# A change to a kernel

A Trainium2 kernel in raw Bass. Each change is traced through the code before it is run; then its result is given, and at the end why.

## The inputs

The reference program's inputs, by name, type and shape:

~~~text
x: float32 [8, 512, 32, 32]
L0_conv_gn_w: float32 [512]
L0_conv_gn_b: float32 [512]
L0_conv_qkv_w: float32 [1536, 512]
L0_conv_qkv_b: float32 [1536]
L0_conv_proj_w: float32 [512, 512]
L0_conv_proj_b: float32 [512]
L1_conv_w_qkv: float32 [1536, 512]
L1_conv_w_dw: float32 [1536, 1, 5, 5]
L1_conv_w_pw: float32 [192, 8, 8]
L1_conv_w_proj: float32 [512, 1024]
L1_conv_bn_gamma: float32 [512]
L1_conv_bn_beta: float32 [512]
~~~

## The kernel

This version passes the check below. Parts that the changes do not touch are left out, as marked.

~~~python
import numpy as np
import concourse.bass as bass
from concourse import mybir
from contextlib import ExitStack
FP32 = mybir.dt.float32
BF16 = mybir.dt.bfloat16
FP16 = mybir.dt.float16
ALU = mybir.AluOpType
ACT = mybir.ActivationFunctionType
AX = mybir.AxisListType
P = 128
B, C, SIDE = 8, 512, 32
N = SIDE * SIDE
HALF = 512
CT = C // P
NB = N // P
# ... lines 17 to 22 left out
HPT = P // D1
PAD = SIDE + 4
TAPS = 25
BAND = 68
TABLE = 32 * 5 * BAND
W_SCALE = 256.0
ATT_EPS = 1e-15
BN_EPS = 1e-5
VK = P + HPT
class Chain:
    def __init__(self, eng, sem, base, per):
        self.eng, self.sem, self.base, self.per, self.n = eng, sem, base, per, 0
# ... lines 35 to 37 left out
    def wait(self, but=0):
# ... lines 39 to 41 left out
def norm_and_qkv(nc, io, keep):
    UNITS = 12
    SLOTS = 3
    STAGES = 4
    with ExitStack() as ctx:
        sb = lambda name, shape, dt=FP32: ctx.enter_context(nc.sbuf_tensor(name, shape, dt))
        sem = lambda name: ctx.enter_context(nc.semaphore(name))
# ... lines 49 to 67 left out
        gstd = sb("group_std", [P, CT])
        scale = [sb(f"gn_scale{i}", [P, CT]) for i in range(2)]
        shift = [sb(f"gn_shift{i}", [P, CT]) for i in range(2)]
# ... lines 71 to 81 stand in the diff
        x_in = [sem(f"b_x_in{i}") for i in range(2)]
        gn_stats = sem("b_gn_stats")
        gn_groups = sem("b_gn_groups")
# ... lines 85 to 105 left out
        with nc.Block() as block:
            @block.sync
            def _(sp):
# ... lines 109 to 118 left out
                sp.dma_start(dw[:], io["w_dw"]).then_inc(dw_in, 16)
                def body(b, par, nxt, after):
                    for u in range(UNITS):
                        if u < 8:
                            sp.wait_ge(qk_evac, 8 * b + u + 1)
                            dst = io["qk_scr"][bass.ds(b, 1), u].rearrange("a p n -> p (a n)")
                        else:
                            sp.wait_ge(v_evac, 4 * b + u - 8 + 1 + 4)
                            j = 2 * (u - 8)
                            dst = io["v_scr"][bass.ds(b, 1), :, j:j + 2, :].rearrange("a p j n -> p (a j n)")
                        sp.dma_start(dst, stage[u % STAGES][:]).then_inc(stored[u % STAGES], 16)
# ... lines 130 to 133 left out
            def _(pe):
# ... lines 135 to 140 left out
                def body(b, par, nxt, after):
                    pe.wait_ge(h_ready, CT * (b + 1))
                    for u in range(UNITS):
# ... lines 144 to 151 left out
                        slot = ps[u % SLOTS]
# ... lines 153 to 169 left out
            def _(act):
# ... lines 171 to 184 left out
                def upper(c):
                    part = slice(c * C, (c + 1) * C)
# ... lines 187 to 209 left out
            def _(dve):
# ... lines 211 to 240 left out
                def affine(b, par, ch):
# ... lines 242 to 249 left out
                    nc.vector.tensor_tensor(shift[par][:], gn_b[:], sq[:], ALU.subtract).then_inc(gn_affine, 1)
                def lower(c):
                    part = slice(c * C, (c + 1) * C)
                    dve.wait_ge(w_high, 2 * c + 2)
                    nc.vector.tensor_tensor(wl[:, :, part], w[:, :, part], wh[:, :, part], ALU.subtract).then_inc(w_split, 1)
# ... lines 255 to 263 left out
                def body(b, par, nxt, after):
# ... lines 265 to 267 left out
                    for u in range(UNITS):
# ... lines 269 to 271 left out
                        else:
# ... lines 273 to 275 left out
                            nc.vector.scalar_tensor_tensor(
                                out=st[:].rearrange("p (a n) -> p a n", a=2), in0=ps[u % SLOTS][:], scalar=1.0 / W_SCALE,
                                in1=v_bias[:].unsqueeze(1).broadcast_to([P, 2, C]), op0=ALU.mult,
                                op1=ALU.add).then_inc(v_evac, 1)
# ... lines 280 to 292 left out
            def _(pool):
                def refill(b, par):
                    pool.wait_ge(h_ready, CT * (b - 1))
                    pool.dma_start(xs[par][:], io["x"][bass.ds(b, 1)].rearrange("a (t p) n -> p (a t) n", p=P)
                                   ).then_inc(x_in[par], 16)
                def split(b, par):
                    for t in range(CT):
                        pool.wait_ge(h_made, CT * b + t + 1)
                        nc.gpsimd.tensor_tensor(hl[par][:, t, :], h32[t % 2][:], hh[par][:, t, :],
# ... lines 302 to 322 stand in the diff
                def body(b, par, nxt, after):
                    if nxt:
                        split(b + 1, 1 - par)
# ... lines 326 to 332 stand in the diff
        own = sb("own_extremes", [P, 6])
        allx = sb("all_extremes", [P, 6])
# ... lines 335 to 340 left out
        with nc.Block() as block:
            @block.gpsimd
            def _(pool):
                pool.wait_ge(asked, 1)
                nc.gpsimd.partition_all_reduce(allx[:], own[:], P, bass.bass_isa.ReduceOp.max).then_inc(reduced, 1)
# ... lines 346 to 365 left out
def attention0(nc, io, keep):
# ... lines 367 to 373 left out
    with ExitStack() as ctx:
        sb = lambda name, shape, dt=FP32: ctx.enter_context(nc.sbuf_tensor(name, shape, dt))
        sem = lambda name: ctx.enter_context(nc.semaphore(name))
# ... lines 377 to 390 left out
        part = [sb(f"max_parts{i}", [P, NB, 2]) for i in range(2)]
# ... lines 392 to 401 left out
        ps_x = [ctx.enter_context(nc.psum_tensor(f"ps_x{i}", [P, 2, HALF], FP32)) for i in range(2)]
# ... lines 403 to 420 left out
        x_ready = sem("c_x_ready")
# ... lines 422 to 451 left out
        def xpos(b, key, first=False):
# ... lines 453 to 455 left out
        def xnum(b, key, first=False):
# ... lines 457 to 473 left out
        def flat(t):
            return t.rearrange("p a n -> p (a n)")
        def upper(t, i):
            return t[:].bitcast(BF16)[:, 2 * i * P + 1:2 * (i + 1) * P:2]
        with nc.Block() as block:
# ... lines 479 to 512 left out
            def _(sp):
# ... lines 514 to 529 left out
                def store(b, m):
                    sp.wait_ge(res_done, 8 * b + m + 1)
                    for name, src in (("x1_scr", ys), ("x1_high", xh), ("x1_low", xl)):
                        dst = io[name][bass.ds(b, 1), :, m // 2, (m % 2) * HALF:(m % 2 + 1) * HALF]
# ... lines 534 to 562 left out
            def _(pe):
# ... lines 564 to 631 left out
                def body(b, par, first, last):
                    for h in range(HEADS0):
# ... lines 634 to 640 left out
                        for j in range(NB):
# ... lines 642 to 650 left out
                            for key in after(h, j, first, last):
                                n, slot = xnum(b, key, first), xslot(b, key, first)
# ... lines 653 to 665 left out
            def _(act):
                def scale_pair(g, m):
                    buf = (qf, kf)[m]
                    act.wait_ge(q_in, 32 * (g + 1))
                    nc.scalar.activation(buf[:, 0:N], buf[:, 0:N], ACT.Identity, bias=magic[:, 0:1],
                                         scale=keep["qinv"][:, m:m + 1]).then_inc(q_scaled, 1)
                def clear_rows(h):
                    act.dma_start(qa[(h + 3) % 4][D0:D0 + MROWS, :], zero_rows[0:MROWS, :]).then_inc(rows_cleared[h % 4], 16)
                def integers(h, m, g):
                    src, dst = ((qf, qa), (kf, ka))[m]
# ... lines 676 to 683 left out
                def evac_turn(hp, par, n, slot):
                    act.wait_ge(x_ready, n + 1)
                    nc.scalar.activation(oc[par][:, hp, :], flat(slot[:]), ACT.Copy,
                                         scale=keep["qscale"][:, 2:3]).then_inc(x_evac, 1)
# ... lines 688 to 704 left out
                def body(b, par, first, last):
                    for h in range(HEADS0):
                        for j in range(NB):
# ... lines 708 to 713 left out
                            nc.scalar.activation(ex[j][:], flat(xslot(b, key, first)[:]), ACT.Exp,
                                                 scale=keep["score_scale"][:]).then_inc(x_evac, 1)
# ... lines 716 to 721 left out
                            for key in after(h, j, first, last):
                                n, slot = xnum(b, key, first), xslot(b, key, first)
# ... lines 724 to 738 left out
            def _(dve):
# ... lines 740 to 745 left out
                def quantise_v(b, par, stage, i, used):
                    rows = slice(2 * i, 2 * i + 2)
# ... lines 748 to 850 left out
def linear_attention(nc, io, keep):
    UN = 12
# ... lines 853 to 859 stand in the diff
        sem = lambda name: ctx.enter_context(nc.semaphore(name))
        w32 = sb("w_qkv1", [P, CT, P])
        wh = [sb(f"w_qkv1_high{i}", [P, CT, P], FP16) for i in range(2)]
        wl = [sb(f"w_qkv1_low{i}", [P, CT, P], FP16) for i in range(2)]
        pwb = sb("w_pointwise_blocks", [P, UN, P])
        mask = sb("head_mask", [P, VK])
# ... lines 866 to 879 stand in the diff
        aT = [sb(f"att_t{i}", [P, NB, P]) for i in range(2)]
        pwc = aT[0][:, 0, 0:UN * D1].rearrange("p (u d) -> p u d", d=D1)
        turned_mask = aT[0][:, 1, 0:HPT]
        ah = [sb(f"att_high_stage{i}", [P, N], FP16) for i in range(2)]
        al = [sb(f"att_low_stage{i}", [P, N], FP16) for i in range(2)]
        ps_x = [ctx.enter_context(nc.psum_tensor(f"ps1_x{i}", [P, 2, HALF], FP32)) for i in range(RING)]
        ps_y = ctx.enter_context(nc.psum_tensor("ps1_y", [P, HALF], FP32))
        ps_kv = ctx.enter_context(nc.psum_tensor("ps1_kv", [P, HALF], FP32))
# ... lines 888 to 894 left out
        tap_in = [sem(f"d_tap_in{i}") for i in range(TBUF)]
        tap_cut = sem("d_tap_cut")
        x_ready = sem("d_x_ready")
        act_evac = sem("d_act_evac")
        dve_evac = sem("d_dve_evac")
        high_made = sem("d_high_made")
# ... lines 901 to 908 stand in the diff
        def step(u, b):
            j, kind = u // 3, u % 3
            seq = [("qkv", u, b)] if u < UN and b < B else []
            if u < UN and kind != Q and b > 0:
                seq.append(("turn", u, b - 1))
            if u < UN and kind == V and b > 1:
                seq.append(("prod", 0, j, b - 2))
# ... lines 916 to 925 left out
            if u > 0 and kind == K and b > 1:
                seq.append(("back", 1, j - 1, b - 2))
            return [k for k in seq if not (k[0] == "turn" and k[2] >= B)]
        def stages():
            for u in range(UN + 1):
                for b in range(B + 2):
                    yield from step(u, b)
# ... lines 933 to 940 stand in the diff
                prod_no[key] = len(prod_no)
# ... lines 942 to 951 stand in the diff
                back_no[key] = len(back_no)
        slot = lambda key: ps_x[ring[key] % RING]
        out_keys, back_keys = list(out_no), list(back_no)
        wp32, wph, wpl = projection_weights(keep)
        def flat(t):
            return t.rearrange("p a n -> p (a n)")
        def pixels(t):
            return t.rearrange("p (y x) -> p y x", x=SIDE)
        with nc.Block() as block:
            @block.gpsimd
            def _(pool):
# ... lines 963 to 979 stand in the diff
                    pool.wait_ge(dve_evac, dve_no[key] + 1)
                    pool.dma_start(io["att_high"][b, :, half * HT + j, :], ah[n % 2][:]).then_inc(a_stored[n % 2], 16)
                    pool.dma_start(io["att_low"][b, :, half * HT + j, :], al[n % 2][:]).then_inc(a_stored[n % 2], 16)
                pool.wait_ge(blocks, 1)
                for c in range(TBUF):
                    clear_edges(c)
                for u in range(UN + 1):
                    for b in range(B + 2):
                        for key in step(u, b):
                            if key[0] == "turn" and key[1] % 3 == K:
                                store_k(0, key[1] // 3, key[2])
                            elif key[0] == "point" and key[1] % 3 == K:
# ... lines 992 to 1000 stand in the diff
            @block.sync
            def _(sp):
# ... lines 1003 to 1006 left out
                def load_x1(u, b):
                    m = B * u + b
                    if m >= 2:
                        sp.wait_ge(x_ready, ring["qkv", (m - 2) // B, (m - 2) % B] + 1)
                    sp.dma_start(xh[m % 2], io["x1_high"][b]).then_inc(x1_in[m % 2], 16)
                    sp.dma_start(xl[m % 2], io["x1_low"][b]).then_inc(x1_in[m % 2], 16)
                def load_k(half, j, b):
                    n = prod_no["prod", half, j, b]
# ... lines 1015 to 1030 stand in the diff
                sp.dma_start(mask[:], io["head_mask"]).then_inc(consts_in, 16)
                load_x1(0, 1)
                for q in range(8):
                    h, l, g = q // 4, q // 2 % 2, q % 2
                    dst = slice(32 * (2 * h + l) + 16 * g, 32 * (2 * h + l) + 16 * g + 16)
                    src = slice(32 * (2 * g + l) + 16 * h, 32 * (2 * g + l) + 16 * h + 16)
                    sp.dma_start(pwc[dst], io["w_pw"][src]).then_inc(consts_in, 16)
                    sp.dma_start(turned_mask[dst], io["head_mask"][src, P:VK]).then_inc(consts_in, 16)
                for c in range(TBUF):
                    load_taps(c)
                for u in range(UN):
                    if u + 1 < UN:
                        load_w(u + 1)
                    for b in range(B):
# ... lines 1045 to 1047 left out
                        if u % 3 == V:
                            load_k(0, u // 3, b)
                        elif u % 3 == Q:
                            load_k(1, u // 3, b)
                    if u == UN - 1:
                        sp.wait_ge(x_ready, ring["qkv", u, B - 1] + 1)
# ... lines 1054 to 1062 stand in the diff
                def free_slot(key):
# ... lines 1064 to 1072 stand in the diff
                    m = B * u + b
                    free_slot(key)
                    if b == 0:
# ... lines 1076 to 1083 left out
                    last.then_inc(x_ready, 1)
                def turn(u, b):
# ... lines 1086 to 1089 left out
                    pe.wait_ge(act_evac, act_no["qkv", u, b] + 1)
                    for i in range(NB):
                        last = nc.tensor.transpose(slot(key)[:, i // 4, (i % 4) * P:(i % 4 + 1) * P],
                                                   raw[b % 2][:, i * P:(i + 1) * P], ident[:])
# ... lines 1094 to 1116 stand in the diff
                    free_slot(key)
                    pe.wait_ge(cv_made, B * u + b + 1)
                    if u == 0 and b == 0:
                        pe.wait_ge(blocks, 1)
                    src = cv[b % 2]
                    if u % 3 == Q:
                        for half in range(2):
                            last = nc.tensor.matmul(slot(key)[:, half, :], pwb[:, u, :], src[:, half * HALF:(half + 1) * HALF],
                                                    start=True, stop=True)
                    else:
                        for i in range(NB):
                            last = nc.tensor.matmul(slot(key)[:, i // 4, (i % 4) * P:(i % 4 + 1) * P], src[:, i * P:(i + 1) * P],
                                                    pwb[:, u, :], start=True, stop=True)
                    last.then_inc(x_ready, 1)
# ... lines 1131 to 1142 stand in the diff
                    free_slot(key)
                    if out_no[key] > 0:
                        pe.wait_ge(dve_evac, dve_no[out_keys[out_no[key] - 1]] + 1)
                    pe.wait_ge(act_evac, act_no[("point", 3 * j + 2, b) if half else ("qkv", 3 * j + 2, b)] + 1)
                    pe.wait_ge(kv_masked, prod_no["prod", half, j, b] + 1)
                    for i in range(NB):
                        dst = slot(key)[:, i // 3, (i % 3) * VK:(i % 3 + 1) * VK] if i < 6 else ps_y[:, (i - 6) * VK:(i - 5) * VK]
                        last = nc.tensor.matmul(dst, qs[out_no[key] % 2][:, i * P:(i + 1) * P], kv[:, half, b, :],
                                                start=True, stop=True)
                    last.then_inc(x_ready, 1)
                def turn_back(half, j, b):
                    key = ("back", half, j, b)
                    free_slot(key)
                    pe.wait_ge(dve_evac, dve_no["out", half, j, b] + 1)
# ... lines 1157 to 1159 left out
                    last.then_inc(x_ready, 1)
# ... lines 1161 to 1169 left out
            def _(act):
                def weights(u):
                    act.wait_ge(w_in, 16 * (u + 1))
                    nc.scalar.activation(w32[:], w32[:], ACT.Copy, scale=W_SCALE).then_inc(w_scaled, 1)
                    act.wait_ge(w_scaled, 2 * u + 1)
                    if u >= 2:
                        act.wait_ge(x_ready, ring["qkv", u - 2, B - 1] + 1)
                    nc.scalar.activation(wh[u % 2][:], w32[:], ACT.Copy).then_inc(w_scaled, 1)
                def qkv(u, b):
                    key = ("qkv", u, b)
                    act.wait_ge(x_ready, ring[key] + 1)
                    m = B * u + b
                    if m >= 2:
                        act.wait_ge(img_made, m - 1)
# ... lines 1184 to 1191 stand in the diff
                        last = nc.scalar.activation(qs[n % 2][:], flat(slot(key)[:]), ACT.Relu, scale=1.0 / W_SCALE)
# ... lines 1193 to 1207 stand in the diff
                    nc.scalar.activation(qs[n % 2][:], flat(slot(key)[:]), ACT.Relu).then_inc(act_evac, 1)
                def high(half, j, b):
                    key = ("back", half, j, b)
                    n = back_no[key]
                    act.wait_ge(x_ready, ring[key] + 1)
                    if n >= 2:
                        act.wait_ge(a_stored[n % 2], 32 * (n // 2))
                    nc.scalar.activation(ah[n % 2][:], flat(slot(key)[:]), ACT.Copy).then_inc(high_made, 1)
                def convolved(u, c):
                    key = ("conv", u, c)
# ... lines 1218 to 1225 stand in the diff
                        act.wait_ge(keep["wp_in"], 32)
                        nc.scalar.activation(wp32[i], wp32[i], ACT.Copy, scale=W_SCALE).then_inc(keep["wp_scaled"], 1)
                    else:
                        act.wait_ge(keep["wp_scaled"], 2)
                        nc.scalar.activation(wph[:, CT * i:CT * (i + 1), :], wp32[i], ACT.Copy).then_inc(keep["wp_scaled"], 1)
                weights(0)
                act.wait_ge(cleared, 1)
                for u in range(UN + 1):
# ... lines 1234 to 1252 left out
                    if u < UN:
                        for c in range(CHUNKS):
                            convolved(u, c)
                            if u == UN - 1 and 1 <= c <= 4:
                                projection(c)
            @block.vector
            def _(dve):
                ch = Chain(dve, chain, 0, 0)
                def weights(u):
# ... lines 1262 to 1281 stand in the diff
                    nc.vector.tensor_tensor(kv[:, half, b, :], ps_kv[:, 0:VK], mask[:], ALU.mult).then_inc(kv_masked, 1)
                def divide(half, j, b):
                    key = ("out", half, j, b)
                    n = out_no[key]
                    dve.wait_ge(x_ready, ring[key] + 1)
                    parts = [(0, 3, slot(key)[:, 0, 0:3 * VK]), (3, 6, slot(key)[:, 1, 0:3 * VK]), (6, 8, ps_y[:, 0:2 * VK])]
# ... lines 1288 to 1294 left out
                    if n >= 2:
                        dve.wait_ge(x_ready, ring[back_keys[n - 2]] + 1)
# ... lines 1297 to 1301 left out
                    last.then_inc(dve_evac, 1)
                def low(half, j, b):
# ... lines 1304 to 1306 left out
                    nc.vector.tensor_tensor(al[n % 2][:], flat(slot(key)[:]), ah[n % 2][:], ALU.subtract).then_inc(dve_evac, 1)
# ... lines 1308 to 1319 left out
                for u in range(UN + 1):
                    for b in range(B + 2):
# ... lines 1322 to 1325 left out
                        elif u > 0 and b < B:
                            by_channel(u - 1, b)
                        for key in step(u, b):
                            if key[0] == "qkv":
# ... lines 1330 to 1341 stand in the diff
                            dve.wait_ge(keep["wp_scaled"], 3 + i)
                            nc.vector.tensor_tensor(wpl[:, part, :], wp32[i], wph[:, part, :], ALU.subtract).then_inc(keep["wp_split"], 1)
def project_and_normalise(nc, io, keep):
    BANKS = 8
    ITEMS = 2 * B
    XT = 3
    KT = 2 * CT
    CP = CT // 2
    with ExitStack() as ctx:
        sb = lambda name, shape, dt=FP32: ctx.enter_context(nc.sbuf_tensor(name, shape, dt))
        sem = lambda name: ctx.enter_context(nc.semaphore(name))
# ... lines 1353 to 1356 left out
        ring = [sb(f"x1_in{i}", [P, CP, N])[:] for i in range(XT - 2)] + [t.rearrange("p (a t) o -> p a (t o)", a=2) for t in w32]
# ... lines 1358 to 1363 left out
        scale = sb("bn_scale", [P, CT])
        shift = sb("bn_shift", [P, CT])
        ps = [ctx.enter_context(nc.psum_tensor(f"ps_y{i}", [P, HALF], FP32)) for i in range(BANKS)]
# ... lines 1367 to 1382 left out
        with nc.Block() as block:
            @block.sync
            def _(sp):
                def load_att(k):
# ... lines 1387 to 1389 left out
                    part = slice((i % 2) * HALF, (i % 2 + 1) * HALF)
                    sp.dma_start(ah[k % 2][:], io["att_high"][i // 2, :, :, part]).then_inc(att_in[k % 2], 16)
                    sp.dma_start(al[k % 2][:], io["att_low"][i // 2, :, :, part]).then_inc(att_in[k % 2], 16)
# ... lines 1393 to 1442 left out
            def _(dve):
# ... lines 1444 to 1447 left out
                def affine(p):
                    part = slice(CP * p, CP * (p + 1))
# ... lines 1450 to 1460 left out
                    nc.vector.tensor_tensor(shift[:, part], beta[:, part], inv[:, part], ALU.subtract).then_inc(affine_ready, 1)
                def add(p, b):
# ... lines 1463 to 1468 left out
                    for c in range(CP):
                        dve.wait_ge(scaled, CP * (B * p + b) + c + 1)
                        nc.vector.tensor_tensor(y[p][:, b, c, :], y[p][:, b, c, :], x_of(p, b)[:, c, :], ALU.add).then_inc(added, 1)
# ... lines 1472 to 1486 left out
            def _(pool):
                def store(p, b):
                    pool.wait_ge(added, CP * (B * p + b + 1))
                    dst = io["out"][b].rearrange("(t p) n -> p t n", p=P)[:, CP * p:CP * (p + 1), :]
                    pool.dma_start(dst, y[p][:, b]).then_inc(stored[b % 2], 16)
# ... lines 1492 to 1496 left out
                for b in range(B):
# ... lines 1498 to 1500 left out
                    if b + XT < B:
                        pool.dma_start(ring[b % XT], io["x1_scr"][b + XT, :, 0:CP, :]).then_inc(x_more[b % XT], 16)
# ... lines 1503 to 1505 left out
                    store(1, b)
                for i in range(2):
# ... lines 1508 to 1515 stand in the diff
        keep = {}
        sb = lambda name, shape: ctx.enter_context(nc.sbuf_tensor(name, shape, FP32))
# ... lines 1518 to 1530 left out
        keep["x_pair"] = [ctx.enter_context(nc.sbuf_tensor(f"x1_pair{i}", [P, 2, CT, N], FP16)) for i in range(2)]
        for name in ("wp_in", "wp_scaled", "wp_split"):
            keep[name] = ctx.enter_context(nc.semaphore(name))
# ... lines 1534 to 1539 left out
def kernel(x, L0_conv_gn_w, L0_conv_gn_b, L0_conv_qkv_w, L0_conv_qkv_b, L0_conv_proj_w, L0_conv_proj_b,
# ... lines 1541 to 1555 left out
    dw = head_tiles(np.asarray(L1_conv_w_dw).reshape(3 * C, TAPS)).reshape(12, P, TAPS).transpose(1, 0, 2)
# ... lines 1557 to 1571 left out
    feeds, io = {}, {}
# ... lines 1573 to 1575 left out
        io[name] = (nc.dram_tensor("in_" + name, a.shape, mybir.dt.from_np(a.dtype), kind="ExternalInput").ap())
    io["qk_scr"] = nc.dram_tensor("qk_scr", (B, 8, P, N), FP32, kind="Internal").ap()
    io["v_scr"] = nc.dram_tensor("v_scr", (B, P, NB, C), FP32, kind="Internal").ap()
# ... lines 1579 to 1586 left out
~~~

## The check

Each version is built for the chip and then run in the instruction-level simulator with its race detector on. The run must end, and the outputs must be finite and agree with the reference within bounds. A version can fail by a data race, a semaphore race, a deadlock, NaN or inf, wrong values, a read of memory that it has not written, or a refusal by the build. The simulator fills memory that was never written with NaN and refuses most reads of bytes that still belong to an earlier tile. The race detector takes semaphore waits and drains, with what follows from them, as order. Queue order serves between TensorE's matmuls and transposes, except in the row-tile case below; on another engine it does not order a compute instruction's write after an earlier compute instruction's read, whatever the distance. It also counts as data races, when nothing orders them, two engines on one PSUM bank and 32-partition quadrant, reads included; two matmuls from different row tiles of one tiling mode into one bank and quadrant; and two Pool instructions in which different Q7 cores both read or both write the same 16 partitions, the cores being counted from each operand's start partition. A wait on an engine's compute instruction covers its earlier compute instructions. Most reads of SBUF or PSUM bytes last written under another tensor's name are refused, padding included.

## Change 1, to the kernel above

~~~diff
--- before.py
+++ after.py
@@ -71,11 +71,13 @@
         ps = [ctx.enter_context(nc.psum_tensor(f"ps_qkv{i}", [P, 2, HALF], FP32)) for i in range(SLOTS)]
         ps_gn = ctx.enter_context(nc.psum_tensor("ps_gn", [P, 2 * CT], FP32))
         dw = sb("w_depthwise", [P, 12, TAPS])
-        table = sb("tap_table", [P, 12, 5, BAND])
+        dwp = [sb(f"w_depthwise_part{i}", [P, 12 * TAPS], FP16) for i in range(2)]
+        table = sb("tap_table", [P, 2, 12, 5, BAND], FP16)
         consts_in = sem("b_consts_in")
         dw_in = sem("b_dw_in")
         table_cleared = sem("b_table_cleared")
         table_filled = sem("b_table_filled")
+        dw_parts = sem("b_dw_parts")
         table_out = sem("b_table_out")
         w_in = [sem(f"b_w_in{c}") for c in range(3)]
         x_first = [sem(f"b_x_first{i}") for i in range(2)]
@@ -302,21 +304,32 @@
                                                 ALU.subtract).then_inc(h_ready, 1)
                 def fill_table():
                     pool.wait_ge(dw_in, 16)
+                    flat_dw = dw[:].rearrange("p u y -> p (u y)")
+                    nc.gpsimd.tensor_scalar(flat_dw, flat_dw, W_SCALE, None, ALU.mult).then_inc(dw_parts, 1)
+                    pool.wait_ge(dw_parts, 1)
+                    nc.gpsimd.tensor_copy(dwp[0][:], flat_dw).then_inc(dw_parts, 1)
+                    pool.wait_ge(dw_parts, 2)
+                    nc.gpsimd.tensor_tensor(dwp[1][:], flat_dw, dwp[0][:], ALU.subtract).then_inc(dw_parts, 1)
+                    pool.wait_ge(dw_parts, 3)
                     pool.wait_ge(table_cleared, 1)
-                    for g in range(4):
-                        rows = slice(32 * g, 32 * (g + 1))
-                        first = 29 + SIDE * (g % 2)
-                        for e in range(5):
-                            last = nc.gpsimd.tensor_copy(table[rows, :, :, first + e],
-                                                         dw[rows].rearrange("p u (y x) -> p u y x", x=5)[:, :, :, e])
+                    for a in range(2):
+                        for g in range(4):
+                            rows = slice(32 * g, 32 * (g + 1))
+                            first = 29 + SIDE * (g % 2)
+                            for e in range(5):
+                                last = nc.gpsimd.tensor_copy(table[rows, a, :, :, first + e],
+                                                             dwp[a][rows].rearrange("p (u y x) -> p u y x", y=5, x=5)[:, :, :, e])
                     last.then_inc(table_filled, 1)
                     pool.wait_ge(table_filled, 1)
-                    for u in range(12):
-                        pool.dma_start(io["tap_table"][u * 4 * TABLE:(u + 1) * 4 * TABLE].rearrange("(c k) -> c k", c=P),
-                                       table[:, u].rearrange("p y k -> p (y k)")).then_inc(table_out, 16)
-                    pool.dma_start(io["tap_table"][48 * TABLE:48 * TABLE + 64].rearrange("(c k) -> c k", c=4),
-                                   table[0:4, 0, 0, 0:16]).then_inc(table_out, 16)
-                nc.gpsimd.memset(table[:].rearrange("p u y k -> p (u y k)"), 0.0).then_inc(table_cleared, 1)
+                    for a in range(2):
+                        start = a * (48 * TABLE + 64)
+                        for u in range(12):
+                            dst = io["tap_table"][start + u * 4 * TABLE:start + (u + 1) * 4 * TABLE]
+                            pool.dma_start(dst.rearrange("(c k) -> c k", c=P),
+                                           table[:, a, u].rearrange("p y k -> p (y k)")).then_inc(table_out, 16)
+                        pool.dma_start(io["tap_table"][start + 48 * TABLE:start + 48 * TABLE + 64].rearrange("(c k) -> c k", c=4),
+                                       table[0:4, a, 0, 0, 0:16]).then_inc(table_out, 16)
+                nc.gpsimd.memset(table[:].rearrange("p a u y k -> p (a u y k)"), 0.0).then_inc(table_cleared, 1)
                 split(0, 0)
                 refill(2, 0)
                 fill_table()
@@ -326,7 +339,7 @@
                     if after:
                         refill(b + 3, 1 - par)
                 pairs(pool, body, loops=2)
-                pool.wait_ge(table_out, 13 * 16)
+                pool.wait_ge(table_out, 26 * 16)
 def quant_params(nc, io, keep):
     with ExitStack() as ctx:
         sb = lambda name, shape, dt=FP32: ctx.enter_context(nc.sbuf_tensor(name, shape, dt))
@@ -853,7 +866,8 @@
     HT = 4
     K, V, Q = range(3)
     RING = 3
-    CHUNKS = 8
+    CHUNKS = 16
+    BANDS = CHUNKS // 2
     TBUF = 3
     with ExitStack() as ctx:
         sb = lambda name, shape, dt=FP32: ctx.enter_context(nc.sbuf_tensor(name, shape, dt))
@@ -866,14 +880,16 @@
         ident = sb("ident1", [P, P])
         xh, xl = [[t[:, i] for t in keep["x_pair"]] for i in range(2)]
         raw = [sb(f"qkv1_{i}", [P, N]) for i in range(2)]
-        img = sb("rows_of_x", [P, SIDE, B, PAD])
-        tap = [sb(f"tap_band{i}", [P, 2, 2 * 5 * BAND]) for i in range(TBUF)]
-        inside = sb("band_inside", [P, 4])
+        rh = [sb(f"qkv1_high{i}", [P, N], FP16) for i in range(2)]
+        rl = sb("qkv1_low", [P, N], FP16)
+        img = sb("rows_of_x", [P, SIDE, 2 * B, PAD], FP16)
+        tap = [sb(f"tap_band{i}", [P, 2, 2, 2 * 5 * BAND], FP16) for i in range(TBUF)]
+        inside = sb("band_inside", [P, 4], FP16)
         cx = sb("conv_of_x", [P, 2, 16, B * SIDE])
         cv = [sb(f"conv{i}", [P, N]) for i in range(2)]
-        kT = [sb(f"k_relu_t{i}", [P, NB, P]) for i in range(2)]
-        kTl = [sb(f"k_relu_t_back{i}", [P, NB, P]) for i in range(2)]
-        vT = [sb(f"v_t{i}", [P, NB, VK]) for i in range(2)]
+        kT = sb("k_relu_t", [P, 2, N], FP16)
+        kTl = [sb(f"k_relu_t_back{i}", [P, 2, NB, P], FP16) for i in range(2)]
+        vT = [sb(f"v_t{i}", [P, 2, NB, VK], FP16) for i in range(2)]
         kv = sb("kv", [P, 2, B, VK])
         qs = [sb(f"q_relu{i}", [P, N]) for i in range(2)]
         den = sb("den", [P, NB, HPT])
@@ -901,8 +917,11 @@
         img_made = sem("d_img_made")
         cv_made = sem("d_cv_made")
         kv_ready = sem("d_kv_ready")
+        kv_high = sem("d_kv_high")
         kv_masked = sem("d_kv_masked")
-        k_stored = [sem(f"d_k_stored{i}") for i in range(2)]
+        k_stored = sem("d_k_stored")
+        raw_high = sem("d_raw_high")
+        conv_low = sem("d_conv_low")
         k_back = [sem(f"d_k_back{i}") for i in range(2)]
         a_stored = [sem(f"d_a_stored{i}") for i in range(2)]
         chain = sem("d_chain")
@@ -933,8 +952,12 @@
                 if u < UN:
                     for c in range(CHUNKS):
                         yield ("conv", u, c)
-        DVE_KINDS = ("out", "back")
-        ring, act_no, dve_no, prod_no, out_no, back_no = {}, {}, {}, {}, {}, {}
+        DVE_KINDS = ("out", "back", "conv", "qkv")
+        def halved(key):
+            return key[0] in ("turn", "point") and key[1] % 3 != Q
+        def by_dve(key):
+            return key[0] in DVE_KINDS or halved(key)
+        ring, act_no, dve_no, prod_no, out_no, back_no, half_no = {}, {}, {}, {}, {}, {}, {}
         held = []
         for key in stages():
             if key[0] == "prod":
@@ -942,10 +965,12 @@
                 continue
             ring[key] = len(ring)
             held.append(key)
-            if key[0] in DVE_KINDS:
+            if by_dve(key):
                 dve_no[key] = len(dve_no)
-            else:
+            if key[0] == "qkv" or not by_dve(key):
                 act_no[key] = len(act_no)
+            if halved(key):
+                half_no[key] = len(half_no)
             if key[0] == "out":
                 out_no[key] = len(out_no)
             if key[0] == "back":
@@ -963,17 +988,18 @@
                 for lo, hi in ((0, 2), (PAD - 2, PAD)):
                     nc.gpsimd.memset(img[:, :, :, lo:hi].rearrange("p c b y -> p (c b) y"), 0.0)
                 for i in range(2):
-                    last = nc.gpsimd.memset(vT[i][:].rearrange("p a b -> p (a b)"), 1.0)
+                    nc.gpsimd.memset(vT[i][:, 0].rearrange("p a b -> p (a b)"), 1.0)
+                    last = nc.gpsimd.memset(vT[i][:, 1].rearrange("p a b -> p (a b)"), 0.0)
                 last.then_inc(cleared, 1)
                 def clear_edges(m):
-                    pool.wait_ge(tap_in[m % TBUF], 64 * (m // TBUF + 1))
-                    edges = tap[m % TBUF][:].rearrange("p h (t k) -> p (h t) k", k=BAND)[:, :, SIDE - 2:SIDE + 2]
-                    nc.gpsimd.tensor_tensor(edges, edges, inside[:].unsqueeze(1).broadcast_to([P, 20, 4]),
+                    pool.wait_ge(tap_in[m % TBUF], 128 * (m // TBUF + 1))
+                    edges = tap[m % TBUF][:].rearrange("p a h (t k) -> p (a h t) k", k=BAND)[:, :, SIDE - 2:SIDE + 2]
+                    nc.gpsimd.tensor_tensor(edges, edges, inside[:].unsqueeze(1).broadcast_to([P, 40, 4]),
                                             ALU.mult).then_inc(tap_cut, 1)
                 def store_k(half, j, b):
                     n = 16 * j + 8 * half + b
-                    pool.wait_ge(act_evac, act_no[("point", 3 * j, b) if half else ("turn", 3 * j, b)] + 1)
-                    pool.dma_start(io["k_scr"][half, j, b], kT[n % 2][:].rearrange("p i c -> p (i c)")).then_inc(k_stored[n % 2], 16)
+                    pool.wait_ge(dve_evac, dve_no[("point", 3 * j, b) if half else ("turn", 3 * j, b)] + 1)
+                    pool.dma_start(io["k_scr"][half, j, b], kT[:].rearrange("p i c -> p (i c)")).then_inc(k_stored, 16)
                 def store_att(half, j, b):
                     key = ("back", half, j, b)
                     n = back_no[key]
@@ -992,9 +1018,9 @@
                                 store_k(1, key[1] // 3, key[2])
                             elif key[0] == "back":
                                 store_att(*key[1:])
-                    for c in range(CHUNKS):
-                        m = CHUNKS * u + c + TBUF
-                        if m < CHUNKS * UN:
+                    for c in range(BANDS):
+                        m = BANDS * u + c + TBUF
+                        if m < BANDS * UN:
                             clear_edges(m)
                 for i in range(2):
                     pool.wait_ge(a_stored[i], 32 * len(back_keys) // 2)
@@ -1015,16 +1041,17 @@
                     if n >= 2:
                         sp.wait_ge(kv_ready, n - 1)
                     kept = 16 * j + 8 * half + b
-                    sp.wait_ge(k_stored[kept % 2], 16 * (kept // 2 + 1))
-                    sp.dma_start(kTl[n % 2][:].rearrange("p i c -> p (i c)"), io["k_scr"][half, j, b]).then_inc(k_back[n % 2], 16)
+                    sp.wait_ge(k_stored, 16 * (kept + 1))
+                    sp.dma_start(kTl[n % 2][:].rearrange("p a i c -> p (a i c)"), io["k_scr"][half, j, b]).then_inc(k_back[n % 2], 16)
                 def load_taps(m):
                     if m >= TBUF:
-                        sp.wait_ge(x_ready, ring["conv", (m - TBUF) // CHUNKS, (m - TBUF) % CHUNKS] + 1)
-                    c = m % CHUNKS
-                    for g in range(4):
-                        src = bass.AP(io["tap_table"].tensor, (m // CHUNKS * 4 + g) * TABLE + c * 10 * BAND,
-                                      [[1, 32], [TABLE // 2, 2], [1, 10 * BAND]])
-                        sp.dma_start(tap[m % TBUF][32 * g:32 * (g + 1)], src).then_inc(tap_in[m % TBUF], 16)
+                        sp.wait_ge(x_ready, ring["conv", (m - TBUF) // BANDS, 2 * ((m - TBUF) % BANDS) + 1] + 1)
+                    c = m % BANDS
+                    for a in range(2):
+                        for g in range(4):
+                            first = a * (48 * TABLE + 64) + (m // BANDS * 4 + g) * TABLE + c * 10 * BAND
+                            src = bass.AP(io["tap_table"].tensor, first, [[1, 32], [TABLE // 2, 2], [1, 10 * BAND]])
+                            sp.dma_start(tap[m % TBUF][32 * g:32 * (g + 1), a], src).then_inc(tap_in[m % TBUF], 16)
                 load_w(0)
                 load_x1(0, 0)
                 sp.dma_start(ident[:], io["ident"]).then_inc(consts_in, 16)
@@ -1054,9 +1081,9 @@
                         src = io["w_proj1"].rearrange("(a t p) o -> a p t o", p=P, a=2)
                         for i in range(2):
                             sp.dma_start(wp32[i], src[i]).then_inc(keep["wp_in"], 16)
-                    for c in range(CHUNKS):
-                        m = CHUNKS * u + c + TBUF
-                        if m < CHUNKS * UN:
+                    for c in range(BANDS):
+                        m = BANDS * u + c + TBUF
+                        if m < BANDS * UN:
                             load_taps(m)
             @block.tensor
             def _(pe):
@@ -1064,9 +1091,9 @@
                     n = ring[key] - RING
                     if n >= 0:
                         former = held[n]
-                        if former[0] in DVE_KINDS:
+                        if former in dve_no:
                             pe.wait_ge(dve_evac, dve_no[former] + 1)
-                        else:
+                        if former in act_no:
                             pe.wait_ge(act_evac, act_no[former] + 1)
                 def qkv(u, b):
                     key = ("qkv", u, b)
@@ -1094,23 +1121,23 @@
                     last.then_inc(x_ready, 1)
                 def conv(u, c):
                     key = ("conv", u, c)
-                    m = CHUNKS * u + c
+                    m = BANDS * u + c // 2
                     free_slot(key)
                     if c == 0:
                         pe.wait_ge(img_made, B * (u + 1))
                     if u == 0 and c == 0:
                         pe.wait_ge(cleared, 1)
                     pe.wait_ge(tap_cut, m + 1)
-                    bands = tap[m % TBUF][:].rearrange("p h (t k) -> p h t k", k=BAND)
-                    for il in range(2):
-                        for dy in range(5):
+                    bands = tap[m % TBUF][:].rearrange("p a h (t k) -> p a h t k", k=BAND)
+                    for dy in range(5):
+                        for part in ((0, 1) if dy == 0 else (1, 0)):
                             for g in range(2):
                                 for h in range(2):
-                                    lhsT = bands[64 * g:64 * (g + 1), h, 5 * il + dy, 0:2 * SIDE]
+                                    rows = img[64 * g:64 * (g + 1), 16 * h + c, 0:B if part else 2 * B, dy:dy + SIDE]
                                     last = nc.tensor.matmul(
-                                        slot(key)[64 * h:64 * (h + 1), g, il * 256:(il + 1) * 256], lhsT,
-                                        img[64 * g:64 * (g + 1), 16 * h + 2 * c + il, :, dy:dy + SIDE],
-                                        start=(dy == 0), stop=(dy == 4))
+                                        slot(key)[64 * h:64 * (h + 1), g, 0:256 if part else HALF],
+                                        bands[64 * g:64 * (g + 1), part, h, 5 * (c % 2) + dy, 0:2 * SIDE], rows,
+                                        start=(dy == 0 and part == 0), stop=(dy == 4 and part == 0))
                     last.then_inc(x_ready, 1)
                 def point(u, b):
                     key = ("point", u, b)
@@ -1131,12 +1158,13 @@
                 def products(half, j, b):
                     n = prod_no["prod", half, j, b]
                     pe.wait_ge(k_back[n % 2], 16 * (n // 2 + 1))
-                    pe.wait_ge(act_evac, act_no[("point", 3 * j + 1, b) if half else ("turn", 3 * j + 1, b)] + 1)
+                    pe.wait_ge(dve_evac, dve_no[("point", 3 * j + 1, b) if half else ("turn", 3 * j + 1, b)] + 1)
                     if n > 0:
                         pe.wait_ge(kv_masked, n)
                     for i in range(NB):
-                        last = nc.tensor.matmul(ps_kv[:, 0:VK], kTl[n % 2][:, i, :], vT[b % 2][:, i, :],
-                                                start=(i == 0), stop=(i == NB - 1))
+                        for m, (kp, vp) in enumerate(((0, 0), (0, 1), (1, 0))):
+                            last = nc.tensor.matmul(ps_kv[:, 0:VK], kTl[n % 2][:, kp, i, :], vT[b % 2][:, vp, i, :],
+                                                    start=(i == 0 and m == 0), stop=(i == NB - 1 and m == 2))
                     last.then_inc(kv_ready, 1)
                 def outputs(half, j, b):
                     key = ("out", half, j, b)
@@ -1184,8 +1212,10 @@
                         uu, bb = (m - 2) // B, (m - 2) % B
                         if uu % 3 != Q:
                             act.wait_ge(x_ready, ring["turn", uu, bb] + 1)
-                    last = nc.scalar.activation(raw[b % 2][:], flat(slot(key)[:]), ACT.Copy, scale=1.0 / W_SCALE)
-                    if u % 3 == Q:
+                    nc.scalar.activation(rh[b % 2][:], flat(slot(key)[:]), ACT.Copy, scale=1.0 / W_SCALE).then_inc(raw_high, 1)
+                    if u % 3 != Q:
+                        last = nc.scalar.activation(raw[b % 2][:], flat(slot(key)[:]), ACT.Copy, scale=1.0 / W_SCALE)
+                    else:
                         n = out_no["out", 0, u // 3, b]
                         if n >= 2:
                             act.wait_ge(x_ready, ring[out_keys[n - 2]] + 1)
@@ -1193,15 +1223,15 @@
                     last.then_inc(act_evac, 1)
                 def to_k(key, n):
                     act.wait_ge(x_ready, ring[key] + 1)
-                    if n >= 2:
-                        act.wait_ge(k_stored[n % 2], 16 * (n // 2))
-                    nc.scalar.activation(kT[n % 2][:].rearrange("p i c -> p (i c)"), flat(slot(key)[:]), ACT.Relu).then_inc(act_evac, 1)
+                    if n >= 1:
+                        act.wait_ge(k_stored, 16 * n)
+                    nc.scalar.activation(kT[:, 0, :], flat(slot(key)[:]), ACT.Relu).then_inc(kv_high, 1)
                 def to_v(key, n):
                     act.wait_ge(x_ready, ring[key] + 1)
                     if n >= 2:
                         act.wait_ge(kv_ready, n - 1)
-                    nc.scalar.activation(vT[n % 2][:, :, 0:P], flat(slot(key)[:]).rearrange("p (i c) -> p i c", c=P),
-                                         ACT.Copy).then_inc(act_evac, 1)
+                    nc.scalar.activation(vT[n % 2][:, 0, :, 0:P], flat(slot(key)[:]).rearrange("p (i c) -> p i c", c=P),
+                                         ACT.Copy).then_inc(kv_high, 1)
                 def to_q(key, n):
                     act.wait_ge(x_ready, ring[key] + 1)
                     act.wait_ge(x_ready, ring[out_keys[n - 2]] + 1)
@@ -1218,8 +1248,8 @@
                     act.wait_ge(x_ready, ring[key] + 1)
                     if u > 0:
                         act.wait_ge(cv_made, B * u)
-                    nc.scalar.activation(cx[:, :, 2 * c:2 * c + 2, :].rearrange("p g i n -> p g (i n)"), slot(key)[:],
-                                         ACT.Copy).then_inc(act_evac, 1)
+                    nc.scalar.activation(cx[:, :, c, :], slot(key)[:, :, 256:HALF], ACT.Copy,
+                                         scale=1.0 / W_SCALE).then_inc(conv_low, 1)
                 def projection(c):
                     i = (c - 1) % 2
                     if c < 3:
@@ -1262,20 +1292,41 @@
                     dve.wait_ge(w_scaled, 2 * u + 2)
                     nc.vector.tensor_tensor(wl[u % 2][:], w32[:], wh[u % 2][:], ALU.subtract).then_inc(w_split, 1)
                 def by_x(u, b):
-                    dve.wait_ge(act_evac, act_no["qkv", u, b] + 1)
+                    key = ("qkv", u, b)
+                    m = B * u + b
+                    dve.wait_ge(raw_high, m + 1)
+                    if m > 0:
+                        dve.wait_ge(img_made, m)
+                    nc.vector.scalar_tensor_tensor(rl[:], flat(slot(key)[:]), 1.0 / W_SCALE, rh[b % 2][:],
+                                                   ALU.mult, ALU.subtract).then_inc(dve_evac, 1)
                     if b == 0 and u > 0:
                         dve.wait_ge(x_ready, ring["conv", u - 1, CHUNKS - 1] + 1)
-                    nc.vector.transpose(img[:, :, b, 2:2 + SIDE].rearrange("p c y -> p y c"),
-                                        pixels(raw[b % 2][:])).then_inc(img_made, 1)
+                    nc.vector.transpose(img[:, :, b, 2:2 + SIDE].rearrange("p c y -> p y c"), pixels(rh[b % 2][:]))
+                    dve.wait_ge(dve_evac, dve_no[key] + 1)
+                    nc.vector.transpose(img[:, :, B + b, 2:2 + SIDE].rearrange("p c y -> p y c"),
+                                        pixels(rl[:])).then_inc(img_made, 1)
+                def convolved(u, c):
+                    key = ("conv", u, c)
+                    dve.wait_ge(conv_low, CHUNKS * u + c + 1)
+                    nc.vector.scalar_tensor_tensor(cx[:, :, c, :], slot(key)[:, :, 0:256], 1.0 / W_SCALE, cx[:, :, c, :],
+                                                   ALU.mult, ALU.add).then_inc(dve_evac, 1)
                 def by_channel(u, b):
                     if b == 0:
-                        dve.wait_ge(act_evac, act_no["conv", u, CHUNKS - 1] + 1)
+                        dve.wait_ge(dve_evac, dve_no["conv", u, CHUNKS - 1] + 1)
                     if b >= 2:
                         dve.wait_ge(x_ready, ring["point", u, b - 2] + 1)
                     elif u > 0:
                         dve.wait_ge(x_ready, ring["point", u - 1, B - 2 + b] + 1)
                     rows = cx[:].rearrange("p g i n -> p (g i) n")[:, :, b * SIDE:(b + 1) * SIDE]
                     nc.vector.transpose(pixels(cv[b % 2][:])[:, :, ::-1], rows.rearrange("p c y -> p y c")).then_inc(cv_made, 1)
+                def low_k(key, n):
+                    dve.wait_ge(kv_high, half_no[key] + 1)
+                    nc.vector.scalar_tensor_tensor(kT[:, 1, :], flat(slot(key)[:]), 0.0, kT[:, 0, :],
+                                                   ALU.max, ALU.subtract).then_inc(dve_evac, 1)
+                def low_v(key, n):
+                    dve.wait_ge(kv_high, half_no[key] + 1)
+                    nc.vector.tensor_tensor(vT[n % 2][:, 1, :, 0:P], flat(slot(key)[:]).rearrange("p (i c) -> p i c", c=P),
+                                            vT[n % 2][:, 0, :, 0:P], ALU.subtract).then_inc(dve_evac, 1)
                 def mask_kv(half, j, b):
                     n = prod_no["prod", half, j, b]
                     dve.wait_ge(kv_ready, n + 1)
@@ -1330,12 +1381,23 @@
                                 by_x(*key[1:])
                                 if b == 4 and u + 1 < UN:
                                     weights(u + 1)
+                            elif key[0] == "turn" and key[1] % 3 == K:
+                                low_k(key, 16 * (key[1] // 3) + key[2])
+                            elif key[0] == "turn":
+                                low_v(key, prod_no["prod", 0, key[1] // 3, key[2]])
+                            elif key[0] == "point" and key[1] % 3 == K:
+                                low_k(key, 16 * (key[1] // 3) + 8 + key[2])
+                            elif key[0] == "point" and key[1] % 3 == V:
+                                low_v(key, prod_no["prod", 1, key[1] // 3, key[2]])
                             elif key[0] == "prod":
                                 mask_kv(*key[1:])
                             elif key[0] == "out":
                                 divide(*key[1:])
                             elif key[0] == "back":
                                 low(*key[1:])
+                    if u < UN:
+                        for c in range(CHUNKS):
+                            convolved(u, c)
                     if u == UN - 1:
                         for i in range(2):
                             part = slice(CT * i, CT * (i + 1))
@@ -1508,8 +1570,8 @@
                     pool.wait_ge(stored[i], 16 * B)
 def build(nc, io):
     scratch = lambda name, shape, dt=FP32: nc.dram_tensor(name, shape, dt, kind="Internal").ap()
-    io["tap_table"] = scratch("tap_table_scr", (48 * TABLE + 64,))
-    io["k_scr"] = scratch("k_relu_t_scr", (2, CT, B, P, N))
+    io["tap_table"] = scratch("tap_table_scr", (2 * (48 * TABLE + 64),), FP16)
+    io["k_scr"] = scratch("k_relu_t_scr", (2, CT, B, P, 2 * N), FP16)
     io["att_high"] = scratch("att_high_scr", (B, P, 2 * CT, N), FP16)
     io["att_low"] = scratch("att_low_scr", (B, P, 2 * CT, N), FP16)
     with ExitStack() as ctx:
~~~

### Trace

**Step 1. The diff, hunk by hunk.**
- Norm stage declarations: `dwp` (two FP16 tiles of 300), `table` becomes `[P, 2, 12, 5, BAND]` FP16, new semaphore `dw_parts`.
- `fill_table`: Pool scales `dw`, splits it into high and low, fills two tables, stores with 26 DMAs. The final wait becomes `26 * 16`.
- `linear_attention` constants: `CHUNKS` 16, `BANDS` 8.
- Tiles: `rh` (2), `rl` (1), `img` FP16 with 2B images, `tap` with a part axis, `inside` FP16, one `kT`, `kTl` and `vT` with a part axis.
- Semaphores: `kv_high`, single `k_stored`, `raw_high`, `conv_low`.
- Numbering: `by_dve`, `halved`, `half_no`; "qkv" is counted in both `dve_no` and `act_no`.
- Pool: `vT` memsets, `clear_edges` at 128 per band, `store_k` waits on `dve_evac`, band loops.
- SP: `load_k`, `load_taps`, band loops.
- PE: `free_slot` may wait twice; `conv` accumulates three terms; `products` runs three passes.
- ACT: `qkv` evacuates to `rh` first; `to_k`, `to_v` and `convolved` change.
- DVE: `by_x` now reads PSUM; new `convolved`, `low_k`, `low_v`, and their dispatch.
- Scratch: `tap_table` and `k_scr` doubled in elements, FP16.

**Step 2. Tap table on Pool.** Does each new access have an order? The scale is in place on `dw` after `dw_in`, then `pool.wait_ge(dw_parts, 1)`, `2` and `3` separate scale, copy, subtract and the fills. The memset is covered by `table_cleared`. The stores follow `table_filled`. DMA count: 2 × (12 + 1) = 26, matching the final wait. Table bytes: 2·12·5·68·2 = 16320, the old 12·5·68·4. The 64-element tail reads columns 0 to 15 of the first row, and fills start at column 29, so it stores zeros. This closes.

**Step 3. Tap bands.** Eight DMAs of 16 per load give 128, matching `128 * (m // TBUF + 1)`. Band m = 3 waits for `ring["conv", 0, 1]`, the second chunk of band 0, before overwriting buffer 0. The last, m = 95, waits for band 92's second chunk: u = 11, chunk 2·4+1 = 9. Offsets are `a * (48 * TABLE + 64)` plus the former address, inside the doubled scratch. `edges` has 2·2·10 = 40 rows, matching the broadcast. The writer of `inside` is in left-out lines, so its new FP16 type cannot be judged there.

**Step 4. Conv accumulation.** For dy = 0 the order is part 0, then part 1. Part 0 writes 2B·32 = 512 columns, one bank, with `start=True`; part 1 then adds to columns 0 to 255. At dy = 4 the order is (1, 0), so the closing matmul is part 0 with `stop`. Could one start clear another group's bits? The four (g, h) groups lie in bank g and partitions 64h to 64h+63, hence separate bank and quadrant pairs. Row tiles g = 0 and 1 go to different banks. Columns 256 to 511 hold the low image times the high taps. The sums are right.

**Step 5. Conv evacuation.** ACT reads `slot(key)[:, :, 256:HALF]` into `cx` and raises `conv_low`. DVE waits `conv_low >= 16u + c + 1`, then reads columns 0 to 255. ACT has no later read of that slot, so the two engines are ordered in the bank. `free_slot` finds "conv" in `dve_no` only, and that DVE instruction follows ACT's. Overwriting `cx` at u > 0 waits `cv_made >= 8u`. Sound.

**Step 6. The qkv evacuation.** The same question applies here: are ACT and DVE kept apart in the slot's banks? ACT issues

`nc.scalar.activation(rh[b % 2][:], flat(slot(key)[:]), ...).then_inc(raw_high, 1)`

and, for K and V, next

`last = nc.scalar.activation(raw[b % 2][:], flat(slot(key)[:]), ...)`, whose increment is `act_evac`.

DVE's `by_x` does `dve.wait_ge(raw_high, m + 1)`, then for m > 0 `dve.wait_ge(img_made, m)`, then `scalar_tensor_tensor(rl[:], flat(slot(key)[:]), ...)`.

First trip, u = 0, b = 0, m = 0: `raw_high` reaches 1 when the first activation completes. ACT then reads all 1024 columns of slot 0 into `raw[0]`. DVE, released by `raw_high >= 1`, reads the same 1024 columns, both banks, all four quadrants. Nothing in `by_x` waits for `act_evac`; the removed line was exactly `dve.wait_ge(act_evac, act_no["qkv", u, b] + 1)`.

Could another wait order them? `img_made` is raised by DVE itself and concerns item m − 1. `raw_high` is attached to the first activation, so it covers ACT instructions up to that one, not the next. ACT's second activation has no wait on `dve_evac` either. A middle trip, u = 1, b = 3, m = 11: ACT may pass `img_made >= 10`, DVE passes `raw_high >= 12` and `img_made >= 11`, and the overlap is the same. For Q, u = 2, the second reader is the `qs` Relu activation of the same slot, possibly after an `x_ready` wait that does not concern DVE's read. The last trip, u = 11, b = 7, is also Q.

Both accesses are reads, but the Trainium skill's PSUM page says ScalarE and VectorE reading one bank and quadrant together raise `PSUM_COLLISION`, and that colliding reads return wrong data. The check counts reads too. The pair is unordered from the first item.

**Step 7. Freeing the qkv slot.** `free_slot` waits on both `dve_evac` and `act_evac` for "qkv", so PE does not overwrite early. This does not help between the two readers.

**Step 8. Images.** Overwriting `rh` waits `img_made >= m - 1`, after both transposes of m − 2. `rl` is rewritten only after `img_made >= m`. The second transpose waits for the `rl` write through `dve_evac`. All ordered.

**Step 9. k and v halves.** ACT writes `kT[:, 0]` after `k_stored >= 16n`, DVE waits `kv_high` at `half_no + 1`, writes `kT[:, 1]`, and Pool stores after `dve_evac`. At n = 0 there is no wait and no earlier user. ACT reads the slot once here, so the DVE read follows it. `vT` reuse waits `kv_ready >= n - 1`, and `products` waits `dve_evac`, later than ACT's half. In `products`, start is only at i = 0, m = 0. This closes.

**Step 10. Space.** `img`, `tap`, `kTl` and `vT` keep their bytes; `rh` and `rl` add 6144, and `kT` saves 4096. Growth is about 2 KiB, and the full total cannot be formed from the printed lines.

**Step 11. Weighing.** One fault stands: ACT's second read of each qkv slot and DVE's new read of it are ordered by nothing, from the first item, on every schedule. No deadlock or illegal operand was found ahead of it; the unseen writer of `inside` is the remaining uncertainty. The forecast is a data race reported as a PSUM bank conflict between ScalarE and VectorE.

Verdict before the run: it fails with a data race (chance of passing: 5 in 100).

### Result

The version failed with a data race.

~~~text
PsumBankConflict: PSUM bank conflict (core 0): DVE READ(ps1_x0) and the earlier Activation READ(ps1_x0) both use PSUM bank 0, partitions 0-31, and nothing orders them: the earlier instruction is Activation instruction #1071 and engine DVE is only synchronized with Activation instructions through #1070.
Prior Instruction I-35097 : ACT Activation out=[dt.float32@qkv1_0_set:[[1024, 128], [1, 1024]]] in=[dt.float32@ps1_x0_set:[[1024, 128], [1, 1024]], 0, 0.00390625, 0] func=ActivationFunctionType.Copy  update:S[d_act_evac]++1
Current Instruction I-36887 : DVE TensorScalarPtr wait:S[d_raw_high]>=1 out=[dt.float16@qkv1_low_set:[[1024, 128], [1, 1024]]] in=[dt.float32@ps1_x0_set:[[1024, 128], [1, 1024]], 0.00390625, dt.float16@qkv1_high0_set:[[1024, 128], [1, 1024]]] op0=AluOpType.mult reverse0=False op1=AluOpType.subtract reverse1=False apply_transpose=False is_tensor_scalar_addr=False is_scalar_tensor_tensor=True is_tensor_tensor_scan=False negate_second_output=False  update:S[d_dve_evac]++1
~~~

## Why change 1 failed

Another version passed the same check. Against the failing version:

~~~diff
--- before.py
+++ after.py
@@ -920,7 +920,6 @@
         kv_high = sem("d_kv_high")
         kv_masked = sem("d_kv_masked")
         k_stored = sem("d_k_stored")
-        raw_high = sem("d_raw_high")
         conv_low = sem("d_conv_low")
         k_back = [sem(f"d_k_back{i}") for i in range(2)]
         a_stored = [sem(f"d_a_stored{i}") for i in range(2)]
@@ -1212,7 +1211,7 @@
                         uu, bb = (m - 2) // B, (m - 2) % B
                         if uu % 3 != Q:
                             act.wait_ge(x_ready, ring["turn", uu, bb] + 1)
-                    nc.scalar.activation(rh[b % 2][:], flat(slot(key)[:]), ACT.Copy, scale=1.0 / W_SCALE).then_inc(raw_high, 1)
+                    nc.scalar.activation(rh[b % 2][:], flat(slot(key)[:]), ACT.Copy, scale=1.0 / W_SCALE)
                     if u % 3 != Q:
                         last = nc.scalar.activation(raw[b % 2][:], flat(slot(key)[:]), ACT.Copy, scale=1.0 / W_SCALE)
                     else:
@@ -1294,7 +1293,7 @@
                 def by_x(u, b):
                     key = ("qkv", u, b)
                     m = B * u + b
-                    dve.wait_ge(raw_high, m + 1)
+                    dve.wait_ge(act_evac, act_no[key] + 1)
                     if m > 0:
                         dve.wait_ge(img_made, m)
                     nc.vector.scalar_tensor_tensor(rl[:], flat(slot(key)[:]), 1.0 / W_SCALE, rh[b % 2][:],
~~~

For item m = 0, ScalarE issues two reads of the same slot. The first writes `rh` and raises `raw_high`; the second, `nc.scalar.activation(raw[b % 2][:], flat(slot(key)[:]), ...)`, raises only `act_evac`. In `by_x`, `dve.wait_ge(raw_high, m + 1)` needs 1, so VectorE reads `ps1_x0` for `rl` once the first activation is done. The message says this: DVE is synchronized through Activation #1070, while #1071, the copy into `qkv1_0`, is the earlier reader in bank 0, partitions 0-31. For Q items the unordered second read is the Relu into `qs`.

The deciding rule stands in the PSUM skill page and in the message: two engines on one bank and quadrant need an order, reads included. In the kernel before the change, `by_x` read `raw` in SBUF, after `act_evac`, so no VectorE read of the slot existed.

The repair waits on `act_evac` at `act_no[key] + 1`, which the last activation raises for K, V and Q alike. The wait covers that last activation's read of the slot, so it cures the race; it also covers the earlier write of `rh`. A chip would be harmed where the reads overlap: the skill page measured `PSUM_COLLISION` and wrong data for a ScalarE read with a VectorE read. This kernel was not run on one.

The trace in hindsight. Step 6 decided it: it named the two engines, the slot, the wait met too early and the removed `act_evac` wait, and its trips recount correctly (m = 11 needs `raw_high >= 12` and `img_made >= 11`; u = 11 is Q). Step 3 left the writer of `inside` open and step 10 left the space total open. The repair touches neither, so the pass shows that the build fits and that the simulator finds the new types good enough. No second fault was named.

To carry over. When a change makes a second engine read a PSUM slot directly, check that its wait covers the other engine's last read of that slot, not only the instruction that produced the value it needs.
